# A change to a kernel

A Trainium2 kernel in raw Bass. Each change is traced through the code before it is run; then its result is given, and at the end why.

## The kernel

This version passes the check below. Parts that the changes do not touch are left out, as marked.

~~~python
from contextlib import ExitStack
import concourse.bass as bass
from concourse import mybir
F32 = mybir.dt.float32
F16 = mybir.dt.float16
I32 = mybir.dt.int32
ALU = mybir.AluOpType
ACT = mybir.ActivationFunctionType
AX_X = mybir.AxisListType.X
P = 128
N = 6250
D = 768
E = 100000
DC = D // P
NBR = (N + P - 1) // P
NB = 50
# ... lines 17 to 20 left out
CT = 17
CW = 18
NT = NBR * CT
ACCS = 4
# ... lines 25 to 30 left out
NS = 32
K = NX * NS
H = 384
HC = H // P
KC = K // P
GB = 3
G = P // NS
EPS_LN = 1e-5
EPS_L2 = 1e-12
XS = 2.0 ** 10
AS = 2.0 ** -8
# ... lines 42 to 45 left out
def wait(eng, sem, value):
    if isinstance(value, int) and value <= 0:
        return
    eng.wait_ge(sem, value)
# ... lines 50 to 67 left out
        self.eng, self.sem, self.n, self.base = eng, sem, 0, 0
# ... lines 69 to 71 left out
        self.n += 1
        ins.then_inc(self.sem, 1)
        self.eng.wait_ge(self.sem, self.base + self.n)
def gnn_ffn(nc, x, src, dst, W1, b1, W2, b2, phi, scale, w1, eb1, w2, eb2, out):
    src_pad = nc.dram_tensor("src_pad", (QC * P, P), I32).ap()
# ... lines 77 to 82 stand in the diff
    part_dram = nc.dram_tensor("part_dram", (NBR * P, D), F32).ap()
    cw_dram = nc.dram_tensor("cw_dram", (NBR * P, 2 * K), F16).ap()
    with ExitStack() as top:
        def sb(name, shape, dt):
            return top.enter_context(nc.sbuf_tensor(name, shape, dt))
        ident16 = sb("ident16", [P, P], F16)
        valid = sb("valid", [P, NB], F32)
        iota_x = sb("iota_x", [P, P, CW], F16)
        dloc = sb("dloc", [P, NT + CW - CT], F16)
        idx = sb("idx", [P, NT], I32)
        tab = sb("tab", [1, 4 * NBR], I32)
        dinv = sb("dinv", [P, NBR], F32)
        dinv_as = sb("dinv_as", [P, NBR], F32)
        dinv_s2 = sb("dinv_s2", [P, NBR], F32)
# ... lines 97 to 100 left out
        slots, phi_mem, misc_mem, rows_mem, sums_mem = pieces(xs, (DC * K, DC * K, 4 * D, CT * D, G * HC * D))
# ... lines 102 to 105 left out
        w_in = [nc.alloc_semaphore(f"w_in{q}") for q in range(2)]
        sems.extend(w_in)
        prepare(nc, x, src, dst, src_pad, dst_pad, tab_dram, xs[:, :].rearrange("p (b d) -> p b d", b=NBR), dloc, idx, tab, dinv, dinv_as,
                lnf, lnb, valid, ident16, iota_x, table1, W1, W2, w_in)
# ... lines 110 to 113 left out
        w2_place = sums_mem[:, :].rearrange("p (g c d) -> p g c d", g=G, c=HC)
        with ExitStack() as mid:
            phi_h = phi_mem[:, 0:DC * K].rearrange("p (c k) -> p c k", c=DC)
            phi_l = phi_mem[:, DC * K:2 * DC * K].rearrange("p (c k) -> p c k", c=DC)
            brow2 = mid.enter_context(nc.sbuf_tensor("brow2", [P, D], F32))
            scl = mid.enter_context(nc.sbuf_tensor("scl", [P, 1], F32))
            with ExitStack() as conv:
                def sbc(name, shape, dt):
                    return conv.enter_context(nc.sbuf_tensor(name, shape, dt))
                Ws = sbc("Ws", [P, 4 * DC * D], F16)
# ... lines 124 to 130 stand in the diff
            second_layer(nc, table2, idx, dloc, tab, dinv_g, brow2, valid, phi_h, phi_l, scl, slots, ident16, iota_x,
                         x_pad, x2_dram, cw_dram, rows_mem, sums_mem, misc_mem, w1, w2, w1_first, w1_second, w2_place, w1_in, w2_in,
                         xn_mem, dw_mem)
            mixture(nc, w1, eb1, w2, eb2, slots, cw_dram, part_dram, x2_dram, ident16, out, rows_mem, w1_first, w1_second, w2_place, w1_in, w2_in,
                    iota_x, idx, xn_mem, dw_mem, brow2)
def prepare(nc, x, src, dst, src_pad, dst_pad, tab_dram, acc, dloc, idx, tab, dinv, dinv_as,
            lnf, lnb, valid, ident16, iota_x, table1, W1, W2, w_in):
    with ExitStack() as ctx:
        sems = phase_semaphores(nc, ctx)
        def sem(name):
            sems.append(nc.alloc_semaphore(name))
            return sems[-1]
        def sb(name, shape, dt):
            return ctx.enter_context(nc.sbuf_tensor(name, shape, dt))
        def ps(name, shape, dt):
            return ctx.enter_context(nc.psum_tensor(name, shape, dt))
        TR = 5
        YB = 3
        DG = 3
        WB = DC * K // D
        XCH = 7
        NCH = NBR // XCH
# ... lines 153 to 161 left out
        ident32 = sb("ident32", [P, P], F32)
# ... lines 163 to 168 left out
        stage = arena[:, :].rearrange("p (s d) -> p s d", s=TR)
# ... lines 170 to 173 left out
        same, before = (m.rearrange("p (n q) -> p n q", q=QC) for m in pieces(early[:, P * QC + 3 * P:], (NB * QC, NB * QC)))
# ... lines 175 to 274 left out
        rooted = sem("rooted")
# ... lines 276 to 312 left out
        with nc.Block() as block:
            @block.sync
            def _(sp):
# ... lines 316 to 321 left out
                def load_x(c):
                    at, end = c * XCH, (c + 1) * XCH
# ... lines 324 to 393 left out
            def _(act):
# ... lines 395 to 426 left out
                def load_x(c):
                    at, end = c * XCH, min((c + 1) * XCH, NBR - 1)
# ... lines 429 to 466 left out
            def _(pe):
# ... lines 468 to 476 left out
                def normalised(first, end):
                    for b in range(first, end):
                        pe.wait_ge(dg_ready[b % 2], b // 2 + 1)
                        wait(pe, row_lo, b - YB + 1)
                        for at, e in ((0, 512), (512, D)):
                            mm = nc.tensor.matmul(ps_y[:, b % YB, at:e], dg[:, b % DG, :], acc[:, b, at:e], start=True, stop=True)
                        mm.then_inc(y_ready, 1)
                def turn_tiles(of, done):
                    for q in range(QC):
                        mm = nc.tensor.transpose(psT[:, q * P:(q + 1) * P], of[:, q, :], ident32[:, :])
                    mm.then_inc(done, 1)
                pe.wait_ge(codes, 3)
                for q in range(QC):
                    mm = nc.tensor.matmul(psT[0:NB, 512:512 + NB], before[:, :, q], ones16[:, 0:NB], start=(q == 0), stop=(q == QC - 1))
# ... lines 491 to 493 left out
                for q in range(QC):
                    mm = nc.tensor.matmul(psT[:, 0:NB], below[:, :, q], same[:, :, q], start=False, stop=(q == QC - 1))
# ... lines 496 to 509 left out
                last = (NCH - 1) * XCH
# ... lines 511 to 518 left out
            def _(v):
# ... lines 520 to 539 left out
                def moments(c, n):
                    b = of_dve(c)[n]
                    v.wait_ge(x_in[c], x_whole(c))
                    for q in range(2):
                        last = v.bn_stats(st[:, n, q, :], acc[:, b, q * (D // 2):(q + 1) * (D // 2)])
# ... lines 545 to 730 left out
                def low_half(b):
                    v.wait_ge(row_hi, b + 1)
                    v.scalar_tensor_tensor(stage[:, b % TR, D:2 * D], ps_y[:, b % YB, 0:D], lnb[:, b:b + 1], stage[:, b % TR, 0:D],
                                           ALU.add, ALU.subtract).then_inc(row_lo, 1)
                def tile_places():
                    v.wait_ge(tiles_in, 16 * 2 * QC)
                    for q in range(QC):
                        last = v.tensor_scalar(work2[:, q, :], raw_dst[:, q, :], bk128[:, q:q + 1], None, ALU.subtract)
                    last.then_inc(tiles_f, 1)
                    v.tensor_copy(work[:, :, :], raw_src[:, :, :]).then_inc(tiles_f, 1)
                def tile_codes():
                    v.wait_ge(tiles_t, 1)
                    v.tensor_copy(dloc[:, 0:NT], psT[:, 0:NT]).then_inc(tiles_s, 1)
# ... lines 744 to 787 left out
def power_scale(nc, v, link, val, pw, sc, inv, top):
# ... lines 789 to 792 left out
    link(v.tensor_scalar(inv, pw, 1.0 / top, None, ALU.mult))
def own_block(eng, tab, i):
    w = eng.value_load(tab[0:1, 4 * i + 1:4 * i + 2], min_val=0, max_val=255)
    return eng.snap(w & 63).with_bounds(min_val=0, max_val=NBR - 1)
def own_sum(eng, tab, i):
    w = eng.value_load(tab[0:1, 4 * i + 1:4 * i + 2], min_val=0, max_val=255)
    return eng.snap(w >> 6).with_bounds(min_val=0, max_val=ACCS - 1)
def donor_sum(eng, tab, i):
    return eng.value_load(tab[0:1, 4 * i + 2:4 * i + 3], min_val=0, max_val=ACCS - 1)
def pieces(mem, sizes):
    at = 0
# ... lines 804 to 810 stand in the diff
        def sem(name):
            sems.append(nc.alloc_semaphore("a_" + name))
# ... lines 813 to 824 stand in the diff
        W1s = tuple(p.rearrange("p (c d) -> p c d", c=DC) for p in pieces(Ws, (DC * D, DC * D)))
        W2s = tuple(p.rearrange("p (c d) -> p c d", c=DC) for p in pieces(Ws[:, 2 * DC * D:], (DC * D, DC * D)))
        Wf1 = phi_f[:, :, :].rearrange("p c k -> p (c k)")[:, 0:DC * D]
        Wf2 = phi_mem[:, 0:2 * DC * D].bitcast(F32)
        sqw = Ws[:, 2 * DC * D:].bitcast(F32)
        norm, sq0, sq1 = pieces(phi_mem[:, :].bitcast(F32), (K, K, K))
        sq = (sq0, sq1)
        SQ_AT = 4
        NORM_AT = SQ_AT + DC + 2
        RECIP_AT = NORM_AT + 1
# ... lines 835 to 842 left out
        fsum = sb("fsum", [P, 2], F32)
# ... lines 844 to 848 left out
        pw = sb("pw", [P, 1], F32)
        sc1 = sb("sc1", [P, 1], F32)
        sc2 = sb("sc2", [P, 1], F32)
        sh = sb("sh", [P, 1], F32)
        st = sb("st", [P, 1], F32)
# ... lines 854 to 859 stand in the diff
        part = ctx.enter_context(nc.psum_tensor("a_part", [P, 2 * 1024], F32))
        ps_t = ctx.enter_context(nc.psum_tensor("a_ps_t", [P, 2, 1024], F16))
        ps_o = ctx.enter_context(nc.psum_tensor("a_ps_o", [P, 1024], F32))
        gathered = [sem(f"gathered{t}") for t in range(RING)]
# ... lines 864 to 873 stand in the diff
             "b_in", "p_in", "ones", "f1_r", "bsq_r", "sq2_r", "col_part", "f1_sum", "col_sum", "f2_r", "f2_sum", "f2_read", "normed1", "normed2", "scaled", "scaled2",
             "hi1", "hi2", "lo1", "lo2", "bound_r", "bound_s", "out_r", "sqp_r", "sqp_sum", "normed", "rooted", "unit", "hip", "lop", "f1_read", "dve"))
        ps_s = ps_t[:, :, :].rearrange("p h n -> p (h n)").bitcast(F32)
# ... lines 877 to 894 stand in the diff
                        sp.dma_start(own[:, i % 2, :], table[bass.ds(b * P, P), :]).then_inc(self_in[i % 2], 16)
                    if i < NBR - 1:
                        sp.dma_start(x_pad[i * P:(i + 1) * P, :], x[i * P:(i + 1) * P, :]).then_inc(x_copied, 16)
                    if i == NBR - 1:
                        sp.dma_start(x_pad[i * P:N, :], x[i * P:N, :]).then_inc(x_copied, 16)
# ... lines 900 to 911 stand in the diff
                        sp.wait_ge(t_lo, j + 1)
                        sp.dma_start(table2[bass.ds(b * P, P), :], stage[:, j % 2, :]).then_inc(stored[j % 2], 16)
                sp.wait_ge(x_copied, 16 * (NBR + 1))
                sp.wait_ge(stored[0], 16 * ((NBR + 1) // 2))
                sp.wait_ge(stored[1], 16 * (NBR // 2))
            @block.gpsimd
            def _(pool):
                for k in range(NT):
                    t = k % RING
                    wait(pool, consumed, k - RING + 1)
                    pool.indirect_dma_start(out=ring[:, t, :], out_offset=None, in_=table,
                                            in_offset=bass.IndirectOffsetOnAxis(ap=idx[:, k:k + 1], axis=0)).then_inc(gathered[t], 16)
            @block.scalar
            def _(act):
                def wipe():
                    for at in (0, 1024):
                        nc.scalar.activation(part[:, at:at + D], zeros[:, :].to_broadcast([P, D]), ACT.Copy).then_inc(wiped, 1)
                def phi_parts(i):
                    c = i - SQ_AT
                    if 0 <= c < DC:
                        if c == 0:
                            act.wait_ge(p_in, 48)
                            act.wait_ge(lo2, DC)
# ... lines 935 to 937 left out
                    if 0 <= c < DC:
                        act.wait_ge(unit, DC)
                        nc.scalar.activation(phi_h[:, c, :], phi_f[:, c, :], ACT.Copy, scale=US).then_inc(hip, 1)
                act.wait_ge(cleared, 1)
# ... lines 942 to 944 left out
                nc.scalar.activation(acc[:, :, :], zeros[:, :].unsqueeze(2).to_broadcast([P, ACCS, D]), ACT.Copy).then_inc(cleared, 1)
                act.wait_ge(f1_read, 1)
                nc.scalar.activation(wm[:, 0:1], fsum[:, 0:1], ACT.Sqrt).then_inc(normed1, 1)
                act.wait_ge(b_in, 16)
                nc.scalar.activation(u[:, :], brow[:, :], ACT.Square, accum_out=bsq[:, :]).then_inc(bsq_r, 1)
                act.wait_ge(scaled, 1)
                nc.scalar.activation(flat(W1s[0]), Wf1, ACT.Copy, scale=sc1[:, 0:1]).then_inc(hi1, 1)
                act.wait_ge(w2_in, 16 * DC)
                act.wait_ge(f1_r, 1)
                nc.scalar.activation(sqw, Wf2, ACT.Square, accum_out=f2[:, :]).then_inc(f2_r, 1)
                act.wait_ge(f2_read, 1)
                nc.scalar.activation(wm[:, 1:2], fsum[:, 1:2], ACT.Sqrt).then_inc(normed2, 1)
                def t_high(j):
                    if j >= 0:
                        act.wait_ge(prod2, j + 1)
# ... lines 960 to 967 stand in the diff
                        act.wait_ge(based, 2 * i + 1)
                        nc.scalar.activation(acc_rows(a), zeros[:, :].to_broadcast([P, D]), ACT.Copy).then_inc(zeroed, 1)
                        if i < last:
                            act.wait_ge(evicted, i + 1)
                            wipe()
                        act.wait_ge(owned, i + 1)
                        wait(act, v_turned, i)
                        nc.scalar.activation(v2[:, 0, :], tmp[:, :], ACT.Copy, scale=dinv_as[:, bass.ds(b, 1)]).then_inc(v_hi, 1)
                        if i == 0:
                            act.wait_ge(col_part, 1)
                            act.wait_ge(scaled2, 1)
                            nc.scalar.activation(flat(W2s[0]), Wf2, ACT.Copy, scale=sc2[:, 0:1]).then_inc(hi2, 1)
# ... lines 980 to 1007 stand in the diff
                    v.tensor_tensor(pick[:, i % 2], iota_x[:, :, :],
                                    dloc[:, i * CT:i * CT + CW].unsqueeze(1).to_broadcast([P, P, CW]), ALU.is_equal).then_inc(picked, 1)
                link = Chain(v, dve)
                def first_scale():
                    v.wait_ge(f1_sum, 1)
                    v.tensor_copy(fsum[:, 0:1], ps_s[:, 0:1]).then_inc(f1_read, 1)
                    v.wait_ge(normed1, 1)
                    link(v.tensor_scalar(bm[:, :], wm[:, 0:1], float(D) ** 0.5, None, ALU.mult))
                    power_scale(nc, v, link, wm[:, 0:1], pw[:, :], sc1[:, :], inv[:, :], TOP)
# ... lines 1017 to 1029 stand in the diff
                def column_sums():
                    v.wait_ge(f2_r, 1)
                    v.wait_ge(bsq_r, 1)
                    half = 3 * D
                    link(v.tensor_tensor(sqw[:, 0:half], sqw[:, 0:half], sqw[:, half:2 * half], ALU.add))
                    link(v.tensor_tensor(u[:, :], sqw[:, 0:D], sqw[:, D:2 * D], ALU.add))
                    v.tensor_tensor(u[:, :], u[:, :], sqw[:, 2 * D:3 * D], ALU.add).then_inc(col_part, 1)
                def first_low():
                    v.wait_ge(hi1, 1)
                    for c in range(DC):
                        v.scalar_tensor_tensor(W1s[1][:, c, :], Wf1[:, c * D:(c + 1) * D], sc1[:, 0:1], W1s[0][:, c, :], ALU.mult, ALU.subtract).then_inc(lo1, 1)
                def out_bound():
                    link(v.tensor_scalar(top2[:, :], fsum[:, 0:1], 1.001 * D, None, ALU.mult))
# ... lines 1043 to 1054 left out
                def phi_parts(i):
# ... lines 1056 to 1060 left out
                    if i == NORM_AT:
                        v.wait_ge(rooted, 1)
# ... lines 1063 to 1069 left out
                    if 0 <= c < DC:
                        v.tensor_tensor(phi_f[:, c, :], phi_f[:, c, :], norm, ALU.mult).then_inc(unit, 1)
                    c = i - HIGH_AT - 1
                    if 0 <= c < DC:
                        v.wait_ge(unit, DC)
# ... lines 1075 to 1080 stand in the diff
                first_scale()
                def add_own_rows(i):
                    a = own_sum(v, tab, i)
                    wait(v, evicted, i)
                    wait(v, zeroed, i)
                    wait(v, owned, i)
                    v.wait_ge(self_in[i % 2], 16 * (i // 2 + 1))
                    v.tensor_tensor(base[:, :], acc_rows(a), own[:, i % 2, 0:D], ALU.add).then_inc(based, 1)
                    v.wait_ge(based, 2 * i + 1)
                    v.tensor_tensor(base[:, :], base[:, :], own[:, i % 2, D:2 * D], ALU.add).then_inc(based, 1)
                v.wait_ge(cleared, 2)
                add_own_rows(0)
                first_low()
                column_sums()
                second_scale()
                def t_low(j):
# ... lines 1097 to 1115 stand in the diff
                        if i == 0:
                            out_bound()
# ... lines 1118 to 1156 stand in the diff
                    for c in range(first, end):
                        for half, Wp in ((0, Ws[0]), (0, Ws[1]), (1, Ws[0])):
                            for a, z in ((0, 512), (512, D)):
                                mm = nc.tensor.matmul(to[:, a:z], turned_rows[:, half, c * P:(c + 1) * P], Wp[:, c, a:z],
                                                      start=(c == 0 and half == 0 and Wp is Ws[0]), stop=(c == DC - 1 and half == 1))
                    return mm
                def turn(rows):
                    for half in range(2):
# ... lines 1165 to 1170 stand in the diff
                            to = (own_tiles <= t) * 1024
                            n = CT * i + t
                            pe.wait_ge(gathered[n % RING], 16 * (n // RING + 1))
                            for half in range(2):
                                for a, z in ((0, 512), (512, D)):
                                    mm = nc.tensor.matmul(part[:, bass.ds(to + a, z - a)], pick[:, i % 2, :, t], ring[:, n % RING, half * D + a:half * D + z],
# ... lines 1177 to 1188 stand in the diff
                        for at in (0, 512):
                            mm = nc.tensor.matmul(ps_s[:, at:at + 512], ones32[:, :], norm[:, at:at + 512], start=True, stop=True)
                        mm.then_inc(normed, 1)
                    pe.wait_ge(wiped, 2 * i + 2)
                    pe.wait_ge(picked, i + 1)
                    if i == 0:
                        pe.wait_ge(ones, 1)
                        pe.wait_ge(f1_r, 1)
                        nc.tensor.matmul(ps_s[:, 0:1], ones32[:, :], f1[:, :], start=True, stop=True).then_inc(f1_sum, 1)
                    steps(0, 3)
# ... lines 1199 to 1257 stand in the diff
LATE_BINS = range(NBR - 4, NBR)
def row_places(xn_mem, rows_mem):
    *near, = pieces(xn_mem, (2 * D,) * (XN - 2))
    base, *far = pieces(rows_mem[:, ROWS_RING * 2 * D:], (2 * D,) * 3)
    return base, [p.rearrange("p (h d) -> p h d", h=2) for p in near + far]
def spread(rows, n):
    return rows.rearrange("p (d c) -> p c d", c=n)
def second_layer(nc, table, idx, dloc, tab, dinv_g, brow, valid, phi_h, phi_l, scl, slots, ident16, iota_x, x_pad, x2_dram, cw_dram,
                 rows_mem, sums_mem, misc_mem, w1, w2, w1_first, w1_second, w2_place, w1_in, w2_in, xn_mem, dw_mem):
    with ExitStack() as ctx:
        sems = phase_semaphores(nc, ctx)
        def sem(name):
            sems.append(nc.alloc_semaphore("m_" + name))
            return sems[-1]
        def sb(name, shape, dt):
            return ctx.enter_context(nc.sbuf_tensor("m_" + name, shape, dt))
        RING = ROWS_RING
        UNITS = 2 * DC
        PER = UNITS // GB
        LAG = 5
        ng = (NBR + GB - 1) // GB
        acc, own, pick, tmp, xb = pieces(sums_mem, (ACCS * D, 2 * D, P * CW, D, 2 * D))
        acc = acc.rearrange("p (a d) -> p a d", a=ACCS)
        own = own.bitcast(F16).rearrange("p (s d) -> p s d", s=2)
        pick = pick.bitcast(F16).rearrange("p (s n t) -> p s n t", s=2, t=CW)
# ... lines 1283 to 1302 left out
        part = ctx.enter_context(nc.psum_tensor("m_part", [P, 3 * 512], F32))
        ps_t = ctx.enter_context(nc.psum_tensor("m_ps_t", [P, 1024], F16))
        ps_l = ctx.enter_context(nc.psum_tensor("m_ps_l", [P, K], F32))
        ps_s = ctx.enter_context(nc.psum_tensor("m_ps_s", [P, 2, 512], F32))
# ... lines 1307 to 1344 left out
        last = LAG + GB * whole + -(-(ng - whole) * DC // PER)
        with nc.Block() as block:
            @block.sync
            def _(sp):
                for i in range(NBR + 3):
# ... lines 1350 to 1358 left out
                    if 0 <= j < NBR:
                        b2 = own_block(sp, tab, j)
# ... lines 1361 to 1550 left out
            def _(pe):
                for i in range(last):
                    j, k = i - 1, i - 2
                    def steps(first, stop):
                        if i >= NBR:
                            return
                        for t in range(first, stop):
                            n = CT * i + t
                            donor = own_tiles <= t
                            to = (donor * 512, donor * 256)
                            pe.wait_ge(gathered[n % RING], 16 * (n // RING + 1))
                            for half in range(2):
                                for (at, f, e), off in zip(OWN, to):
                                    mm = nc.tensor.matmul(part[:, bass.ds(off + at, e - f)], pick[:, i % 2, :, t],
                                                          ring[:, n % RING, half * D + f:half * D + e],
                                                          start=False, stop=(t == CT - 1 and half == 1), skip_group_check=True)
                            mm.then_inc(consumed, 1)
# ... lines 1568 to 1616 left out
def mixture(nc, w1, eb1, w2, eb2, slots, cw_dram, part_dram, x2_dram, ident16, out, rows_mem, w1_first, w1_second, w2s, w1_head, w2_head, iota_x, idx,
            xn_mem, dw_mem, brow2):
    with ExitStack() as ctx:
        sems = phase_semaphores(nc, ctx)
        def sem(name):
            sems.append(nc.alloc_semaphore("e_" + name))
            return sems[-1]
        def sb(name, shape, dt):
            return ctx.enter_context(nc.sbuf_tensor("e_" + name, shape, dt))
        NG = NX // G
        HG = NG // 2
        HK = KC // 2
        RT = 4 + DC
# ... lines 1630 to 1657 left out
        hb, hT = pieces(idx[:, :].bitcast(F32), (H, H))
# ... lines 1659 to 1664 left out
        ident32 = sb("ident32", [P, P], F32)
# ... lines 1666 to 1678 left out
        inv = sb("inv", [P, 2], F32)
# ... lines 1680 to 1684 left out
        ps_h = ctx.enter_context(nc.psum_tensor("e_ph", [P, 512], F32))
        ps_g = ctx.enter_context(nc.psum_tensor("e_pg", [P, 512], F32))
        ps_e = ctx.enter_context(nc.psum_tensor("e_pe", [P, 1024], F32))
        ps_o = ctx.enter_context(nc.psum_tensor("e_po", [P, 2, 1024], F32))
# ... lines 1689 to 1799 left out
                def hidden(g):
                    act.wait_ge(turned, g + 1)
                    wait(act, down, g)
                    nc.scalar.activation(hT[:, :], ps_g[:, 0:H], ACT.Copy).then_inc(back, 1)
# ... lines 1804 to 1939 left out
                def turn(g):
                    pe.wait_ge(ident_r, 1)
                    pe.wait_ge(act_r, g + 1)
                    wait(pe, back, g)
                    for c in range(HC):
                        mm = nc.tensor.transpose(ps_g[:, c * P:(c + 1) * P], spread(hb[:, :], HC)[:, c, :], ident32[:, :])
                    mm.then_inc(turned, 1)
# ... lines 1947 to 1957 left out
                def product(k):
                    h = units[k][1]
                    pe.wait_ge(cw_in[k % RT], 32 * (k // RT + 1))
                    free_product(pe, k - 2)
                    if k == 0:
                        pe.wait_ge(late_added, DC)
                    for c in range(HK):
                        pe.wait_ge(e_hi, HK * h + c + 1)
                        pe.wait_ge(e_lo, HK * h + c + 1)
                        for half, ee in ((0, eh), (0, el), (1, eh)):
                            for a, e in ((0, 512), (512, D)):
                                mm = nc.tensor.matmul(ps_o[:, k % 2, a:e], cT[k % RT][:, half * HK + c, :], ee[:, HK * h + c, a:e],
                                                      start=(c == 0 and half == 0 and ee is eh), stop=(c == HK - 1 and half == 1))
                    mm.then_inc(prod, 1)
# ... lines 1972 to 2028 left out
~~~

## The check

Each version is built for the chip and then run in the instruction-level simulator with its race detector on. The run must end, and the outputs must be finite and agree with the reference within bounds. A version can fail by a data race, a semaphore race, a deadlock, NaN or inf, wrong values, a read of memory that it has not written, or a refusal by the build. The simulator fills memory that was never written with NaN and refuses most reads of bytes that still belong to an earlier tile.

## Change 1, to the kernel above

~~~diff
--- before.py
+++ after.py
@@ -77,6 +77,7 @@
     dst_pad = nc.dram_tensor("dst_pad", (QC * P, P), I32).ap()
     tab_dram = nc.dram_tensor("tab_dram", (QC * P, 4), I32).ap()
     table1 = nc.dram_tensor("table1", (NBR * P, 2 * D), F16).ap()
+    fac_dram = nc.dram_tensor("fac_dram", (NBR, P), F32).ap()
     x_pad = nc.dram_tensor("x_pad", (NBR * P, D), F32).ap()
     table2 = nc.dram_tensor("table2", (NBR * P, 2 * D), F16).ap()
     x2_dram = nc.dram_tensor("x2_dram", (NBR * P, D), F32).ap()
@@ -124,7 +125,7 @@
                 brow1 = sbc("brow1", [P, D], F32)
                 inv1 = sbc("inv1", [P, 1], F32)
                 out2 = sbc("out2", [P, 1], F32)
-                first_layer(nc, x, x_pad, table1, table2, w_in, b1, b2, phi, scale, Ws, brow1, brow2, inv1, out2, idx, dloc, tab, dinv, dinv_as, dinv_s2,
+                first_layer(nc, x, x_pad, fac_dram, table1, table2, w_in, b1, b2, phi, scale, Ws, brow1, brow2, inv1, out2, idx, dloc, tab, dinv, dinv_as, dinv_s2,
                             dinv_g, phi_h, phi_l, scl, slots, phi_mem, ident16, iota_x, rows_mem, sums_mem, misc_mem)
             xn_mem = mid.enter_context(nc.sbuf_tensor("xn_mem", [P, (XN - 2) * 2 * D], F16))
             dw_mem = mid.enter_context(nc.sbuf_tensor("dw_mem", [P, DW * 2 * K], F16))
@@ -804,7 +805,7 @@
     for n in sizes:
         yield mem[:, at:at + n]
         at += n
-def first_layer(nc, x, x_pad, table, table2, w_in, b1, b2, phi, scale, Ws, brow, brow2, inv, out2, idx, dloc, tab, dinv, dinv_as, dinv_s2,
+def first_layer(nc, x, x_pad, fac_dram, table, table2, w_in, b1, b2, phi, scale, Ws, brow, brow2, inv, out2, idx, dloc, tab, dinv, dinv_as, dinv_s2,
                 dinv_g, phi_h, phi_l, scl, phi_f, phi_mem, ident16, iota_x, rows_mem, sums_mem, misc_mem):
     with ExitStack() as ctx:
         sems = phase_semaphores(nc, ctx)
@@ -813,12 +814,13 @@
             return sems[-1]
         def sb(name, shape, dt):
             return ctx.enter_context(nc.sbuf_tensor("a_" + name, shape, dt))
-        acc, own, pick, tmp, v2, h2 = pieces(sums_mem, (ACCS * D, 2 * D, P * CW, D, D, D))
+        acc, own, pick, tmp, v2, t_mem = pieces(sums_mem, (ACCS * D, 2 * D, P * CW, D, D, D))
         acc = acc.rearrange("p (a d) -> p a d", a=ACCS)
         own = own.bitcast(F16).rearrange("p (s d) -> p s d", s=2)
         pick = pick.bitcast(F16).rearrange("p (s n t) -> p s n t", s=2, t=CW)
         v2 = v2.bitcast(F16).rearrange("p (h d) -> p h d", h=2)
-        h2 = h2.bitcast(F16).rearrange("p (h d) -> p h d", h=2)
+        t_h = t_mem.rearrange("p (c n) -> p c n", c=DC)
+        fac_t, ident32 = t_mem[0:NBR, 0:P], t_mem[:, P:2 * P]
         RING = CT - 1
         ring = rows_mem[:, 0:RING * 2 * D].rearrange("p (t d) -> p t d", t=RING)
         hT = rows_mem[:, RING * 2 * D:].rearrange("p (h d) -> p h d", h=2)
@@ -854,6 +856,8 @@
         invh = sb("invh", [P, 1], F32)
         invt = sb("invt", [P, 1], F32)
         base = sb("base", [P, D], F32)
+        bcol = sb("bcol", [P, DC], F32)
+        fac = sb("fac", [P, 2, P], F32)
         vT, u, stage = pieces(misc_mem, (D, D, 2 * D))
         vT = vT.bitcast(F16).rearrange("p (h d) -> p h d", h=2)
         stage = stage.bitcast(F16).rearrange("p (s d) -> p s d", s=2)
@@ -864,10 +868,11 @@
         x_copied = sem("x_copied")
         self_in = [sem(f"self{s}") for s in range(2)]
         stored = [sem(f"stored{s}") for s in range(2)]
-        (cleared, picked, consumed, based, owned, evicted, zeroed, wiped, v_hi, v_lo, v_turned, vt_hi, vt_lo, prod1, biased, h_hi, h_f, h_lo, h_turned,
-         ht_hi, ht_lo, prod2, t_hi, t_lo) = (sem(n) for n in (
-             "cleared", "picked", "consumed", "based", "owned", "evicted", "zeroed", "wiped", "v_hi", "v_lo", "v_turned", "vt_hi", "vt_lo", "prod1", "biased",
-             "h_hi", "h_f", "h_lo", "h_turned", "ht_hi", "ht_lo", "prod2", "t_hi", "t_lo"))
+        (cleared, picked, consumed, based, owned, evicted, zeroed, wiped, v_hi, v_lo, v_turned, vt_hi, vt_lo, prod1, h_read,
+         ht_hi, ht_lo, prod2, t_hi, t_lo, bc_in, ident_r, fac_s, fac_turned, fac_r, fac_out) = (sem(n) for n in (
+             "cleared", "picked", "consumed", "based", "owned", "evicted", "zeroed", "wiped", "v_hi", "v_lo", "v_turned", "vt_hi", "vt_lo", "prod1", "h_read",
+             "ht_hi", "ht_lo", "prod2", "t_hi", "t_lo", "bc_in", "ident_r", "fac_s", "fac_turned", "fac_r", "fac_out"))
+        fac_in = [sem(f"fac_in{s}") for s in range(2)]
         w1_in, w2_in = w_in
         (b_in, p_in, ones, f1_r, bsq_r, sq2_r, col_part, f1_sum, col_sum, f2_r, f2_sum, f2_read, normed1, normed2, scaled, scaled2, hi1, hi2, lo1, lo2,
          bound_r, bound_s, out_r, sqp_r, sqp_sum, normed, rooted, unit, hip, lop, f1_read, dve) = (sem(n) for n in (
@@ -877,18 +882,20 @@
         def flat(ap):
             return ap[:, :, :].rearrange("p c n -> p (c n)")
         last = NBR - 1
-        def of_prod1(i):
-            return part[:, 0:1024] if i == last else ps_o
-        def of_prod2(i):
-            return part[:, 1024:2048] if i == last else ps_o
-        def turned_h(i):
-            return vT if i == last else hT
+        def unit_place(m, c):
+            if m == last:
+                both = part[:, 0:P], part[:, 512:512 + P], part[:, 1024:1024 + P], part[:, 1536:1536 + P]
+            else:
+                both = (ps_o[:, D:D + P], ps_o[:, D + P:D + 2 * P]) * 2
+            return (*both[0:2], ps_s[:, 512 - P:512], ps_s[:, 1024 - P:1024], *both[2:4])[c]
+        def units_whole(m, c):
+            return DC * m + c + 1 + (m < last and c in (0, 4))
         def acc_rows(a):
             return acc[:, bass.ds(a, 1), :].rearrange("p o d -> p (o d)")
         with nc.Block() as block:
             @block.sync
             def _(sp):
-                for i in range(NBR + 4):
+                for i in range(NBR + 3):
                     if i < NBR:
                         b = own_block(sp, tab, i)
                         wait(sp, based, 2 * (i - 1))
@@ -900,12 +907,22 @@
                         sp.dma_start(x_pad[N:NBR * P, :], x[0:NBR * P - N, :]).then_inc(x_copied, 16)
                     if i == 0:
                         sp.dma_start(brow[:, :], b1.rearrange("(o d) -> o d", o=1).to_broadcast([P, D])).then_inc(b_in, 16)
+                        sp.dma_start(bcol[:, :], b1.rearrange("(c p) -> p c", p=P), allow_slow_non_contiguous=True).then_inc(bc_in, 16)
+                    if i == 1:
+                        sp.wait_ge(fac_r, 1)
+                        sp.dma_start(fac_dram[:, :], fac_t).then_inc(fac_out, 16)
+                        sp.wait_ge(fac_out, 16)
+                    m = i - 1
+                    if 0 <= m < NBR:
+                        of_m = own_block(sp, tab, m)
+                        wait(sp, h_read, DC * (m - 1))
+                        sp.dma_start(fac[:, m % 2, :], fac_dram[bass.ds(of_m, 1), :].to_broadcast([P, P])).then_inc(fac_in[m % 2], 16)
                     if i == SQ_AT - 1:
                         sp.wait_ge(lo1, DC)
                         sp.dma_start(phi_f[:, :, :], phi.rearrange("(c p) e s -> p c (e s)", p=P)).then_inc(p_in, 16)
                         sp.dma_start(scl[:, :], scale.rearrange("(o d) -> o d", o=1).to_broadcast([P, 1])).then_inc(p_in, 16)
                         sp.dma_start(brow2[:, :], b2.rearrange("(o d) -> o d", o=1).to_broadcast([P, D])).then_inc(p_in, 16)
-                    j = i - 4
+                    j = i - 3
                     if j >= 0:
                         b = own_block(sp, tab, j)
                         sp.wait_ge(t_hi, j + 1)
@@ -960,8 +977,13 @@
                         if j == 0:
                             act.wait_ge(out_r, 1)
                         wait(act, stored[j % 2], 16 * (j // 2))
-                        nc.scalar.activation(stage[:, j % 2, 0:D], of_prod2(j)[:, 0:D], ACT.Copy, scale=out2[:, 0:1]).then_inc(t_hi, 1)
-                for i in range(NBR + 2):
+                        nc.scalar.activation(stage[:, j % 2, 0:D], ps_o[:, 0:D], ACT.Copy, scale=out2[:, 0:1]).then_inc(t_hi, 1)
+                def hidden_high(i, c):
+                    k = DC * i + c
+                    act.wait_ge(h_read, k + 1)
+                    wait(act, prod2, i)
+                    nc.scalar.activation(hT[:, 0, c * P:(c + 1) * P], t_h[:, c, :], ACT.Relu).then_inc(ht_hi, 1)
+                for i in range(NBR + 1):
                     if i < NBR:
                         b = own_block(act, tab, i)
                         a = own_sum(act, tab, i)
@@ -980,28 +1002,19 @@
                             act.wait_ge(bound_r, 1)
                             nc.scalar.activation(top2[:, :], top2[:, :], ACT.Sqrt).then_inc(bound_s, 1)
                     if i < last:
-                        t_high(i - 2)
+                        t_high(i - 1)
                     if i == NORM_AT - 1:
                         act.wait_ge(normed, 1)
                         nc.scalar.activation(norm, ps_s[:, 0:K], ACT.Sqrt).then_inc(rooted, 1)
                     if i < NBR:
                         act.wait_ge(v_turned, i + 1)
-                        wait(act, prod1, i)
                         nc.scalar.activation(vT[:, 0, :], ps_t[:, 0, 0:D], ACT.Copy).then_inc(vt_hi, 1)
-                    if i == last:
-                        t_high(i - 2)
-                    if 0 <= i - 1 < NBR:
-                        act.wait_ge(h_turned, i)
-                        if i - 1 < last:
-                            wait(act, prod2, i - 1)
-                        nc.scalar.activation(turned_h(i - 1)[:, 0, :], ps_t[:, 0, 0:D], ACT.Copy).then_inc(ht_hi, 1)
-                    if i > last:
-                        t_high(i - 2)
+                    if i >= last:
+                        t_high(i - 1)
                     if i < NBR:
                         phi_parts(i)
-                        act.wait_ge(biased, i + 1)
-                        wait(act, h_turned, i)
-                        nc.scalar.activation(h2[:, 0, :], u[:, :], ACT.Relu, scale=dinv_s2[:, bass.ds(b, 1)]).then_inc(h_hi, 1)
+                        for c in range(DC):
+                            hidden_high(i, c)
             @block.vector
             def _(v):
                 def choose(i):
@@ -1017,13 +1030,15 @@
                     v.nop().then_inc(scaled, 1)
                     link(v.tensor_scalar(inv[:, :], inv[:, :], 1.0 / (XS * AS), None, ALU.mult))
                 def second_scale():
-                    v.wait_ge(f2_sum, 1)
-                    v.tensor_copy(fsum[:, 1:2], ps_o[:, 0:1]).then_inc(f2_read, 1)
                     v.wait_ge(b_in, 16)
                     link(v.tensor_reduce(col[:, :], brow[:, :], AX_X, ALU.max, apply_absolute_value=True))
                     link(v.tensor_tensor(bm[:, :], bm[:, :], col[:, :], ALU.add))
                     power_scale(nc, v, link, bm[:, :], pw[:, :], sh[:, :], invh[:, :], TOP)
-                    link(v.tensor_scalar(dinv_s2[:, :], dinv[:, :], sh[:, 0:1], None, ALU.mult))
+                    v.tensor_scalar(dinv_s2[:, :], dinv[:, :], sh[:, 0:1], inv[:, 0:1], ALU.mult, ALU.mult).then_inc(fac_s, 1)
+                    v.wait_ge(bc_in, 16)
+                    link(v.tensor_scalar(bcol[:, :], bcol[:, :], sc1[:, 0:1], XS * AS, ALU.mult, ALU.mult))
+                    v.wait_ge(f2_sum, 1)
+                    v.tensor_copy(fsum[:, 1:2], ps_o[:, 0:1]).then_inc(f2_read, 1)
                     v.wait_ge(normed2, 1)
                     power_scale(nc, v, link, wm[:, 1:2], pw[:, :], sc2[:, :], out2[:, :], TOP)
                     v.nop().then_inc(scaled2, 1)
@@ -1075,6 +1090,7 @@
                         v.wait_ge(hip, c + 1)
                         v.scalar_tensor_tensor(phi_l[:, c, :], phi_f[:, c, :], US, phi_h[:, c, :], ALU.mult, ALU.subtract).then_inc(lop, 1)
                 v.memset(zeros[:, :], 0.0).then_inc(cleared, 1)
+                v.tensor_copy(ident32, ident16[:, :]).then_inc(ident_r, 1)
                 choose(0)
                 v.memset(ones32[:, :], 1.0).then_inc(ones, 1)
                 choose(1)
@@ -1097,19 +1113,39 @@
                     if j >= 0:
                         v.wait_ge(prod2, j + 1)
                         v.wait_ge(t_hi, j + 1)
-                        v.scalar_tensor_tensor(stage[:, j % 2, D:2 * D], of_prod2(j)[:, 0:D], out2[:, 0:1], stage[:, j % 2, 0:D],
+                        v.scalar_tensor_tensor(stage[:, j % 2, D:2 * D], ps_o[:, 0:D], out2[:, 0:1], stage[:, j % 2, 0:D],
                                                ALU.mult, ALU.subtract).then_inc(t_lo, 1)
-                for i in range(NBR + 2):
+                def hidden_read(i, c):
+                    v.wait_ge(prod1, units_whole(i, c))
+                    if c == 0:
+                        v.wait_ge(fac_in[i % 2], 16 * (i // 2 + 1))
+                        wait(v, ht_lo, DC * i)
+                    v.scalar_tensor_tensor(t_h[:, c, :], unit_place(i, c), bcol[:, c:c + 1], fac[:, i % 2, :], ALU.add, ALU.mult).then_inc(h_read, 1)
+                def hidden_low(i, c):
+                    v.wait_ge(ht_hi, DC * i + c + 1)
+                    wait(v, prod2, i)
+                    v.scalar_tensor_tensor(hT[:, 1, c * P:(c + 1) * P], t_h[:, c, :], 0.0, hT[:, 0, c * P:(c + 1) * P],
+                                           ALU.max, ALU.subtract).then_inc(ht_lo, 1)
+                def second_low(first, end):
+                    v.wait_ge(hi2, 1)
+                    for c in range(first, end):
+                        v.scalar_tensor_tensor(W2s[1][:, c, :], Wf2[:, c * D:(c + 1) * D], sc2[:, 0:1], W2s[0][:, c, :],
+                                               ALU.mult, ALU.subtract).then_inc(lo2, 1)
+                for i in range(NBR + 1):
                     if i < NBR:
                         b = own_block(v, tab, i)
                         to = donor_sum(v, tab, i)
                         v.wait_ge(consumed, CT * (i + 1))
                         wait(v, v_hi, i)
-                        wait(v, h_lo, i)
+                        wait(v, v_lo, i)
                         v.wait_ge(based, 2 * i + 2)
                         v.tensor_tensor(tmp[:, :], part[:, 0:D], base[:, :], ALU.add).then_inc(owned, 1)
                         v.wait_ge(zeroed, i + 1)
                         v.tensor_tensor(acc_rows(to), acc_rows(to), part[:, 1024:1024 + D], ALU.add).then_inc(evicted, 1)
+                        if i == 0:
+                            v.wait_ge(fac_turned, 1)
+                            v.wait_ge(ident_r, 1)
+                            v.tensor_copy(fac_t, ps_o[0:NBR, D + P:D + 2 * P]).then_inc(fac_r, 1)
                         v.wait_ge(v_hi, i + 1)
                         wait(v, v_turned, i)
                         v.scalar_tensor_tensor(v2[:, 1, :], tmp[:, :], dinv_as[:, bass.ds(b, 1)], v2[:, 0, :], ALU.mult, ALU.subtract).then_inc(v_lo, 1)
@@ -1118,39 +1154,28 @@
                         if i == 1:
                             out_scales()
                     if i < last:
-                        t_low(i - 2)
+                        t_low(i - 1)
                     if i + 2 < NBR:
                         choose(i + 2)
                     if i + 1 < NBR:
                         add_own_rows(i + 1)
                     if i < NBR:
                         v.wait_ge(v_turned, i + 1)
-                        wait(v, prod1, i)
+                        wait(v, prod1, DC * i)
                         v.tensor_copy(vT[:, 1, :], ps_t[:, 1, 0:D]).then_inc(vt_lo, 1)
-                    if i == last:
-                        t_low(i - 2)
-                    if 0 <= i - 1 < NBR:
-                        v.wait_ge(h_turned, i)
-                        if i - 1 < last:
-                            wait(v, prod2, i - 1)
-                        v.tensor_copy(turned_h(i - 1)[:, 1, :], ps_t[:, 1, 0:D]).then_inc(ht_lo, 1)
-                    if i > last:
-                        t_low(i - 2)
+                    if i >= last:
+                        t_low(i - 1)
                     if i < NBR:
                         phi_parts(i)
                         if i == 0:
-                            v.wait_ge(hi2, 1)
-                            for c in range(DC):
-                                v.scalar_tensor_tensor(W2s[1][:, c, :], Wf2[:, c * D:(c + 1) * D], sc2[:, 0:1], W2s[0][:, c, :],
-                                                       ALU.mult, ALU.subtract).then_inc(lo2, 1)
-                        v.wait_ge(prod1, i + 1)
-                        wait(v, h_lo, i)
-                        v.scalar_tensor_tensor(u[:, :], of_prod1(i)[:, 0:D], inv[:, 0:1], brow[:, :], ALU.mult, ALU.add).then_inc(biased, 1)
-                        v.wait_ge(biased, i + 1)
-                        v.tensor_scalar(tmp[:, :], u[:, :], dinv_s2[:, bass.ds(b, 1)], 0.0, ALU.mult, ALU.max).then_inc(h_f, 1)
-                        v.wait_ge(h_f, i + 1)
-                        v.wait_ge(h_hi, i + 1)
-                        v.tensor_tensor(h2[:, 1, :], tmp[:, :], h2[:, 0, :], ALU.subtract).then_inc(h_lo, 1)
+                            second_low(0, DC // 2)
+                        hidden_read(i, 0)
+                        for c in range(1, DC):
+                            hidden_read(i, c)
+                            hidden_low(i, c - 1)
+                        hidden_low(i, DC - 1)
+                        if i == 0:
+                            second_low(DC // 2, DC)
             @block.tensor
             def _(pe):
                 def product(turned_rows, Ws, to=ps_o, first=0, end=DC):
@@ -1165,6 +1190,34 @@
                         for c in range(DC):
                             mm = nc.tensor.transpose(ps_t[:, half, c * P:(c + 1) * P], rows[:, half, c * P:(c + 1) * P], ident16[:, :])
                     return mm
+                def turn_v(m):
+                    pe.wait_ge(v_lo, m + 1)
+                    wait(pe, vt_hi, m)
+                    wait(pe, vt_lo, m)
+                    if m == 0:
+                        pe.wait_ge(f1_read, 1)
+                    if m == NORM_AT - 1:
+                        pe.wait_ge(rooted, 1)
+                    turn(v2).then_inc(v_turned, 1)
+                def hidden_waits(m):
+                    pe.wait_ge(vt_hi, m + 1)
+                    pe.wait_ge(vt_lo, m + 1)
+                    wait(pe, h_read, DC * m)
+                def hidden(m, first, end):
+                    for c in range(first, end):
+                        if c == 4 and m < last:
+                            pe.wait_ge(h_read, DC * m + 2)
+                        for d in range(DC):
+                            for half, Wp in ((0, W1s[0]), (0, W1s[1]), (1, W1s[0])):
+                                mm = nc.tensor.matmul(unit_place(m, c), Wp[:, d, c * P:(c + 1) * P], vT[:, half, d * P:(d + 1) * P],
+                                                      start=(d == 0 and half == 0 and Wp is W1s[0]), stop=(d == DC - 1 and half == 1))
+                        mm.then_inc(prod1, 1)
+                def second_waits(m):
+                    pe.wait_ge(ht_hi, DC * (m + 1))
+                    pe.wait_ge(ht_lo, DC * (m + 1))
+                    wait(pe, t_lo, m)
+                    if m == 0:
+                        pe.wait_ge(lo2, DC)
                 for i in range(NBR):
                     def steps(first, end):
                         for t in range(first, end):
@@ -1177,12 +1230,8 @@
                                                           start=False, stop=(t == CT - 1 and half == 1), skip_group_check=True)
                             mm.then_inc(consumed, 1)
                     own_tiles = pe.value_load(tab[0:1, 4 * i:4 * i + 1], min_val=0, max_val=CT)
-                    if i >= 3:
-                        pe.wait_ge(ht_hi, i - 2)
-                        pe.wait_ge(ht_lo, i - 2)
-                        pe.wait_ge(biased, i - 1)
-                        if i == 3:
-                            pe.wait_ge(lo2, DC)
+                    if i >= 2:
+                        second_waits(i - 2)
                         product(hT, W2s).then_inc(prod2, 1)
                     if i == NORM_AT:
                         pe.wait_ge(sqp_sum, DC - 1)
@@ -1199,59 +1248,44 @@
                     if i == 1:
                         pe.wait_ge(f2_read, 1)
                         pe.wait_ge(col_part, 1)
+                        pe.wait_ge(fac_r, 1)
                         for a, z in ((0, 512), (512, D)):
                             mm = nc.tensor.matmul(ps_o[:, a:z], ones32[:, :], u[:, a:z], start=True, stop=True)
                         mm.then_inc(col_sum, 1)
                     if i >= 1:
-                        pe.wait_ge(v_lo, i)
-                        if i == 1:
-                            pe.wait_ge(f1_read, 1)
-                        if i == NORM_AT:
-                            pe.wait_ge(rooted, 1)
-                        turn(v2).then_inc(v_turned, 1)
+                        turn_v(i - 1)
                     steps(3, 9)
                     if i == 0:
                         pe.wait_ge(f2_r, 1)
                         nc.tensor.matmul(ps_o[:, 0:1], ones32[:, :], f2[:, :], start=True, stop=True).then_inc(f2_sum, 1)
-                    if i >= 2:
-                        pe.wait_ge(h_lo, i - 1)
-                        pe.wait_ge(vt_hi, i)
-                        pe.wait_ge(vt_lo, i)
-                        turn(h2).then_inc(h_turned, 1)
-                    steps(9, 10)
                     if i >= 1:
-                        pe.wait_ge(vt_hi, i)
-                        pe.wait_ge(vt_lo, i)
-                        wait(pe, t_lo, i - 2)
+                        hidden_waits(i - 1)
                         if i == 1:
                             pe.wait_ge(lo1, DC)
                             pe.wait_ge(bound_r, 1)
-                        product(vT, W1s).then_inc(prod1, 1)
-                    steps(10, CT)
-                pe.wait_ge(ht_hi, last - 1)
-                pe.wait_ge(ht_lo, last - 1)
-                pe.wait_ge(biased, last)
+                        wait(pe, t_lo, i - 1)
+                        hidden(i - 1, 0, 2)
+                    steps(9, 10)
+                    if i >= 1:
+                        hidden(i - 1, 2, 4)
+                    steps(10, 11)
+                    if i >= 1:
+                        hidden(i - 1, 4, DC)
+                    steps(11, CT)
+                    if i == 0:
+                        pe.wait_ge(f2_read, 1)
+                        pe.wait_ge(fac_s, 1)
+                        pe.wait_ge(ident_r, 1)
+                        nc.tensor.transpose(ps_o[0:NBR, D + P:D + 2 * P], dinv_s2[:, :], ident32).then_inc(fac_turned, 1)
+                second_waits(last - 1)
                 product(hT, W2s, ps_o, 0, 3)
-                pe.wait_ge(v_lo, last + 1)
-                turn(v2).then_inc(v_turned, 1)
+                turn_v(last)
                 product(hT, W2s, ps_o, 3, DC).then_inc(prod2, 1)
-                pe.wait_ge(vt_hi, last + 1)
-                pe.wait_ge(vt_lo, last + 1)
+                hidden_waits(last)
                 pe.wait_ge(evicted, last + 1)
-                product(vT, W1s, of_prod1(last), 0, 3)
-                pe.wait_ge(h_lo, last)
-                turn(h2).then_inc(h_turned, 1)
-                product(vT, W1s, of_prod1(last), 3, DC).then_inc(prod1, 1)
-                pe.wait_ge(ht_hi, last)
-                pe.wait_ge(ht_lo, last)
-                pe.wait_ge(t_lo, last - 1)
-                product(hT, W2s, ps_o, 0, 5)
-                pe.wait_ge(h_lo, last + 1)
-                turn(h2).then_inc(h_turned, 1)
-                product(hT, W2s, ps_o, 5, DC).then_inc(prod2, 1)
-                pe.wait_ge(ht_hi, last + 1)
-                pe.wait_ge(ht_lo, last + 1)
-                product(turned_h(last), W2s, of_prod2(last)).then_inc(prod2, 1)
+                hidden(last, 0, DC)
+                second_waits(last)
+                product(hT, W2s).then_inc(prod2, 1)
 XN = 8
 DW = 6
 ROWS_RING = 14
~~~

### Trace

1. The hunks in order.
 - New DRAM `fac_dram` (49, 128) F32, passed into `first_layer`.
 - `h2` becomes `t_mem`, viewed as `t_h` [P, 6, 128] and, early, as `fac_t` (columns 0:128, 49 partitions) and `ident32` (128:256).
 - New `bcol` (24 B) and `fac` (1024 B) per partition.
 - Semaphores `biased`, `h_hi`, `h_f`, `h_lo`, `h_turned` go; `h_read`, `bc_in`, `ident_r`, `fac_*` come.
 - `of_prod1`, `of_prod2`, `turned_h` are replaced by `unit_place`, `units_whole`.
 - SP: loads `bcol`, stores `fac_t`, loads one factor row per block into `fac[:, m % 2]`, and shortens the store lag to 3.
 - ACT: `hidden_high` writes `hT` half 0; `t_high(i - 1)`; the `prod1` wait before `vT` goes.
 - DVE: `second_scale` reordered, `dinv_s2` gains `inv`; `hidden_read`, `hidden_low`, `second_low`.
 - PE: layer-1 product made already transposed, six units; `h2` transposes gone; new tail.

2. Algebra. Before: relu((ps·inv + b)·dinv·sh). Now `dinv_s2` = dinv·sh·inv and `bcol` = b·sc1·XS·AS. `inv` was divided by XS·AS in `first_scale` and is otherwise the inverse of `sc1`, so (ps + bcol)·dinv_s2 equals the old value. A unit uses `Wp[:, d, c*P:(c+1)*P]` as stationary and `vT[:, half, d*P:...]` as moving: output partitions are features 128c+p, columns are nodes. `bcol` comes from `"(c p) -> p c"`, the same features. `fac` row b is dinv_s2[n, b] along columns. `hT` chunk c is then what the old transposes made. The values agree.

3. PSUM places. `ps_s` is `ps_t` as 1024 fp32; each half fills 768 F16 = fp32 0:384 of its bank, so 384:512 and 896:1024 are free. `ps_o` 768:896 and 896:1024 share a bank with each other and with product columns 512:768. Suspicion: does DVE read unit 0 while PE writes unit 1 in that bank? `units_whole(m, 0)` = 6m+2, so both are complete. For unit 4, PE first waits `h_read` 6m+2, and DVE waits 6m+6. Units 2 and 3 lie in different banks, so the read of 2 beside the write of 3 is clear. Closed by `(m < last and c in (0, 4))`. The Trainium skill's PSUM page makes bank times quadrant the unit of collision and lets one `first_mm` clear a whole bank's bits; every group in the shared bank finishes before the next starts, so no open sum loses its bits.

4. `ps_o` against `t_high`/`t_low`. PE iteration i runs product(i-2), then before `hidden(i - 1, 0, 2)` waits `t_lo` i-1, which means j = i-2 has been read by both engines (`t_low` waits `t_hi`). The next product at i+1 has `second_waits(i-1)`: `ht_lo` 6i, which follows all reads of units of block i-1. Closed.

5. `ps_t` against `turn_v`. `turn_v(m)` waits `v_lo`, `vt_hi`, `vt_lo`, not `h_read`. Could it overwrite units 2, 3 of m-1 while DVE reads them? DVE issues `v_lo` of m after `hidden_low(m-1, 5)`, whose wait is `ht_hi` 6m; ACT raised that after `h_read` 6m. The completion chain orders it. At m = 11, `rooted` also holds `turn_v`, while the norm matmuls in iteration 12 follow `second_waits(10)`. Closed.

6. `vT` and `hT` overwrite. ACT dropped `wait(act, prod1, i)`. In iteration i-1 it passed `h_read` 6i, each of which followed `prod1`; the last is 6i, so block i-1's matmuls have finished. DVE keeps `wait(v, prod1, DC * i)`. `hT` halves wait `prod2` i, meaning product(i-1) has finished. `t_h[:, c]` is rewritten after DVE's `ht_hi` waits of the previous block. `hidden_low` reads its own engine's `t_h` write only after `ht_hi`, itself after `h_read`, so the same-engine read is ordered too.

7. The factor setup. `ident32` is copied by DVE at the start, PE waits `ident_r` and `fac_s`, transposes [128, 49] into `ps_o[0:49, 896:1024]`, and DVE waits `fac_turned`. PE's column sums in the same bank wait `fac_r`. SP at i = 1 waits `fac_r`, stores, waits `fac_out` 16, then loads row m = 0. `hidden_read(0, 0)` overwrites `fac_t` after `fac_in[0]`, hence after the store; `hidden_read(0, 1)` overwrites `ident32` after `fac_turned`. A later `fac` slot load waits `h_read` 6(m-1), so m-2 is read, and each slot has its own semaphore with one load in flight.

8. First trips for deadlock. DVE's `second_scale` needs `bc_in` (SP i = 0) and `f2_sum` (PE iteration 0 after step 9, from ACT's `f2_r`); ACT's `normed2` needs `f2_read`, raised before DVE waits for it. PE ends iteration 0 with the transpose, needing only things DVE did before its loop. SP iteration 1 issues own rows 1 before it blocks on `fac_r`, so `add_own_rows(1)` is fed. `out_bound` comes after `fac_r`, so PE's column sum is not held by it; PE's `bound_r` in iteration 1 is raised before DVE's first `hidden_read`. `hi2` comes from ACT before DVE's `second_low(0, 3)`.

9. Middle trip n = 20. PE iteration 21: product(19) needs `ht_*` 120 from iteration 19; `turn_v(20)` needs `v_lo` 21, issued before DVE's `t_low(19)`, whose `prod2` 20 is already raised. `hidden(20)` needs `vt_*` 21 and `t_lo` 20, both before DVE's `hidden_read(20, 0)`. Unit 4 needs `h_read` 122, from that DVE iteration. SP stores j = 17 in iteration 20 after ACT and DVE iteration 18. No cycle.

10. Tail. Products: PE i = 2..48 give m = 0..46, then 47 and 48, so `prod2` is 49. `turn_v(48)` inside product(47) matches DVE and ACT, which move `t_*(47)` after `vT` at i = last. `hidden(48)` uses the four `part` banks after `evicted` 49, and no wipe follows at last. `second_waits(48)` includes `t_lo` 48. ACT and DVE iteration 49 take j = 48; SP ends at i = 51 with j = 48.

11. Legality and space. `hidden_read` has one PSUM input, an SBUF tensor and a [P, 1] scalar; `dinv_s2` takes two F32 scalars; ACT writes F16 to SBUF. The `bcol` DMA is strided but carries its permission argument. Space grows 1048 B per partition. With K = 1024 the large tensors are `xs` at least 150528, `Ws` 36864, three D rows 9216, `iota_x` 4608, `idx` 3332, `dloc` 1668: 206216 B, and small ones take roughly 3 KiB, against about 212992. The remaining declarations are left out, so the total cannot be closed, but the printed part fits.

12. Forecast. No printed line yields a fault. The riskiest access is DVE reading units in the bank PE still fills, closed by `units_whole` together with `pe.wait_ge(h_read, DC * m + 2)`. What remains is the space total. A pass is expected.

Verdict before the run: it passes the check (chance of passing: 83 in 100).

### Result

The version passed the check. It also gave the right result on a Trainium2 chip.

## Why change 1 passed

A near version failed with a semaphore race:

~~~text
SemaphoreRace: DVE (I-11390) waits for semaphore $161 a_fac_in >= 16, which can be met by SP (I-1922) (incremented it to 16) and also by SP (I-1958) (incremented it to 32): on hardware the wait may pass after either.
~~~

From that version to this one (the hunks that bear on the fault; 8 others are left out):

~~~diff
--- before.py
+++ after.py
@@ -870,7 +870,8 @@
         stored = [sem(f"stored{s}") for s in range(2)]
         (cleared, picked, consumed, based, owned, evicted, zeroed, wiped, v_hi, v_lo, v_turned, vt_hi, vt_lo, prod1, h_read,
-         ht_hi, ht_lo, prod2, t_hi, t_lo, bc_in, ident_r, fac_s, fac_turned, fac_r, fac_out, fac_in) = (sem(n) for n in (
+         ht_hi, ht_lo, prod2, t_hi, t_lo, bc_in, ident_r, fac_s, fac_turned, fac_r, fac_out) = (sem(n) for n in (
              "cleared", "picked", "consumed", "based", "owned", "evicted", "zeroed", "wiped", "v_hi", "v_lo", "v_turned", "vt_hi", "vt_lo", "prod1", "h_read",
-             "ht_hi", "ht_lo", "prod2", "t_hi", "t_lo", "bc_in", "ident_r", "fac_s", "fac_turned", "fac_r", "fac_out", "fac_in"))
+             "ht_hi", "ht_lo", "prod2", "t_hi", "t_lo", "bc_in", "ident_r", "fac_s", "fac_turned", "fac_r", "fac_out"))
+        fac_in = [sem(f"fac_in{s}") for s in range(2)]
         w1_in, w2_in = w_in
         (b_in, p_in, ones, f1_r, bsq_r, sq2_r, col_part, f1_sum, col_sum, f2_r, f2_sum, f2_read, normed1, normed2, scaled, scaled2, hi1, hi2, lo1, lo2,
@@ -915,5 +917,5 @@
                         of_m = own_block(sp, tab, m)
                         wait(sp, h_read, DC * (m - 1))
-                        sp.dma_start(fac[:, m % 2, :], fac_dram[bass.ds(of_m, 1), :].to_broadcast([P, P])).then_inc(fac_in, 16)
+                        sp.dma_start(fac[:, m % 2, :], fac_dram[bass.ds(of_m, 1), :].to_broadcast([P, P])).then_inc(fac_in[m % 2], 16)
                     if i == SQ_AT - 1:
                         sp.wait_ge(lo1, DC)
@@ -1112,10 +1114,10 @@
                         v.wait_ge(prod2, j + 1)
                         v.wait_ge(t_hi, j + 1)
-                        v.scalar_tensor_tensor(stage[:, j % 2, D:2 * D], of_prod2(j)[:, 0:D], out2[:, 0:1], stage[:, j % 2, 0:D],
+                        v.scalar_tensor_tensor(stage[:, j % 2, D:2 * D], ps_o[:, 0:D], out2[:, 0:1], stage[:, j % 2, 0:D],
                                                ALU.mult, ALU.subtract).then_inc(t_lo, 1)
                 def hidden_read(i, c):
-                    v.wait_ge(prod1, DC * i + c + 1)
+                    v.wait_ge(prod1, units_whole(i, c))
                     if c == 0:
-                        v.wait_ge(fac_in, 16 * (i + 1))
+                        v.wait_ge(fac_in[i % 2], 16 * (i // 2 + 1))
                         wait(v, ht_lo, DC * i)
                     v.scalar_tensor_tensor(t_h[:, c, :], unit_place(i, c), bcol[:, c:c + 1], fac[:, i % 2, :], ALU.add, ALU.mult).then_inc(h_read, 1)
~~~

The place that the near version broke is the wait for a block's factor row. SP loads row m into `fac[:, m % 2, :]` after `wait(sp, h_read, DC * (m - 1))`. For m = 0 the value is -6 and for m = 1 it is 0, so `wait` returns at once and both loads can be in flight together.

The near version raised one `fac_in` for both and waited `16 * (i + 1)`. Its message shows this: DVE's wait for 16 could be met by SP (I-1922), to 16, and by SP (I-1958), to 32; likely these are the loads of rows 0 and 1.

The rule comes from the message and from the Trainium skill's DMA page: increments of two DMAs in flight on one semaphore mix, so a count of 16 need not mean that the first row has landed.

Here `fac_in[m % 2]` is raised and `fac_in[i % 2]` is awaited at `16 * (i // 2 + 1)`. Row 2, the next on semaphore 0, waits for `h_read` 6. DVE reaches that only after its wait for row 0, so each semaphore has one load in flight.

The near version's other printed differences, `units_whole` and `ps_o` in place of `of_prod2(j)`, are not tied to this message; no run here shows what they prevent.

The trace in hindsight. Step 7 decided it: "each slot has its own semaphore with one load in flight". The near version's message confirms that this was a real risk. Step 12 instead named the shared `ps_o` bank as riskiest; step 3 closes that place correctly.



Step 8 places `bound_r` before DVE's first `hidden_read`, but the body of `out_bound` is partly left out. Step 11 takes K = 1024 although the value of NX is not printed, and "roughly 3 KiB" for the small tensors is a guess; its listed sizes do add up to 206216 B. The result settles the space doubt and the order of `bound_r`.

To carry over. When a change adds double-buffered DMA loads, work out the issuing engine's wait for the first two trips; if both loads can be in flight together on one semaphore and a wait counts only one of them, either load may meet that wait; a semaphore and a count per slot, as here, cure it.
